# A change to a kernel

A Trainium2 kernel in raw Bass. Each change is traced through the code before it is run; then its result is given, and at the end why.

## The inputs

From the reference program:

~~~python
kernel_name = 'mk_adj_resnorm_d1_adj_r2_546442'
_drawn_inputs = setup_inputs
def setup_inputs(seed: int=0):
    np.random.seed(seed)
    _w = jnp.asarray
    def _rec_inputs():
        import jax
        import jax.numpy as jnp
        _gk = jax.random.key(seed)
        x = 7.22e-05 + 1 * jax.random.normal(jax.random.fold_in(_gk, 1), (16, 512, 256), jnp.float32)
        _w = (1.0 + jnp.arange(512, dtype=jnp.float32)) ** (-0.5)
        _w = _w / _w.mean()
        _pij = jnp.clip(0.0078125 * _w[:, None] * _w[None, :], 0.0, 1.0)
        _a = jax.random.uniform(jax.random.fold_in(_gk, 2), (512, 512)) < _pij
        _a = jnp.logical_or(_a, jnp.swapaxes(_a, -1, -2))
        _a = jnp.logical_or(_a, jnp.eye(512, dtype=bool))
        _af = _a.astype(jnp.float32)
        _af = _af * jax.random.uniform(jax.random.fold_in(_gk, 3), (512, 512), jnp.float32, 0.05, 0.00390622)
        adj = _af
        return (x, adj)
    x, adj = _rec_inputs()
    def _L0_gnn_setup():
        import jax, jax.numpy as jnp
        import numpy as np
        B, N, D, T = (64, 128, 256, 3)
        def _lin(v, W, b):
            return jnp.einsum('...i,oi->...o', v, W) + b
        key = jax.random.key(seed)
        ks = jax.random.split(key, 12)
        s2 = 1.0 / np.sqrt(2 * D)
        s1 = 1.0 / np.sqrt(D)
        return {'x': jax.random.normal(ks[0], (B, N, D), jnp.float32), 'in_mat': jax.random.uniform(ks[1], (N, N), jnp.float32) / N, 'out_mat': jax.random.uniform(ks[2], (N, N), jnp.float32) / N, 'w3_w': jax.random.normal(ks[3], (D, 2 * D), jnp.float32) * s2, 'w3_b': jnp.zeros((D,), jnp.float32), 'u3_w': jax.random.normal(ks[4], (D, D), jnp.float32) * s1, 'u3_b': jnp.zeros((D,), jnp.float32), 'w4_w': jax.random.normal(ks[5], (D, 2 * D), jnp.float32) * s2, 'w4_b': jnp.zeros((D,), jnp.float32), 'w5_w': jax.random.normal(ks[6], (D, 2 * D), jnp.float32) * s2, 'w5_b': jnp.zeros((D,), jnp.float32), 'u5_w': jax.random.normal(ks[7], (D, D), jnp.float32) * s1, 'u5_b': jnp.zeros((D,), jnp.float32)}
    _L0_gnn_all = _L0_gnn_setup()
    _L0_gnn_in = {k: v for k, v in _L0_gnn_all.items() if k in ('w3_w', 'w3_b', 'u3_w', 'u3_b', 'w4_w', 'w4_b', 'w5_w', 'w5_b', 'u5_w', 'u5_b')}
    del _L0_gnn_all
    return {'x': x, 'adj': adj, 'L0_gnn_w3_w': _L0_gnn_in['w3_w'], 'L0_gnn_w3_b': _L0_gnn_in['w3_b'], 'L0_gnn_u3_w': _L0_gnn_in['u3_w'], 'L0_gnn_u3_b': _L0_gnn_in['u3_b'], 'L0_gnn_w4_w': _L0_gnn_in['w4_w'], 'L0_gnn_w4_b': _L0_gnn_in['w4_b'], 'L0_gnn_w5_w': _L0_gnn_in['w5_w'], 'L0_gnn_w5_b': _L0_gnn_in['w5_b'], 'L0_gnn_u5_w': _L0_gnn_in['u5_w'], 'L0_gnn_u5_b': _L0_gnn_in['u5_b']}
def setup_inputs(seed=0):
    import zlib
    import numpy as np
    out = dict(_drawn_inputs(seed))
    spreads = {'L0_gnn_w3_b': (0.0, 0.46),
     'L0_gnn_u3_b': (0.0, 0.406),
     'L0_gnn_w4_b': (0.0, 0.8),
     'L0_gnn_w5_b': (0.0, 0.1),
     'L0_gnn_u5_b': (0.0, 0.1)}
    factors = {'L0_gnn_w3_w': 2.889, 'L0_gnn_w4_w': 7.03}
    for name, (base, spread) in spreads.items():
        noise = np.random.default_rng([zlib.crc32(name.encode()), seed]).standard_normal(out[name].shape)
        drawn = base * np.exp(spread * noise) if base else spread * noise
        out[name] = jnp.asarray(drawn.astype(out[name].dtype))
    for name, factor in factors.items():
        out[name] = (out[name] * factor).astype(out[name].dtype)
    return out
~~~

## The kernel

This version passes the check below. Parts that the changes do not touch are left out, as marked.

~~~python
from contextlib import ExitStack
import concourse.bass as bass
from concourse import mybir
P = 128
F32 = mybir.dt.float32
F32R = mybir.dt.float32r
ALU = mybir.AluOpType
ACT = mybir.ActivationFunctionType
STEPS = 3
EPS = 1e-5
WARM_PRODUCTS = 9
def gated_graph_resnorm(nc, B, N, D, x, x_t, adj_t, u3_t, w4_t, w3_t, w5_t, u5_t, biases, out):
    C = N // P
    K = D // P
    PAIRS = B // 2
    UNITS = 2 * STEPS
    Q = P // 32
    E = 32
    QF = C * D // Q
    HALVES = 2
    HN = N // HALVES
    CH = C // HALVES
    PRODUCTS = 7
    COMBINED = 4
    SNAPS = 3
    PLAIN = 2
    A11, A12, A22, A21, S1, S2, S3, S4 = range(4 + COMBINED)
    H11, H21, T1, H22, T2, T3, T4 = range(3 + COMBINED)
    assert N == 512 and K == 2 and C * D == K * N
    with ExitStack() as ctx:
        def sb(name, shape, dt=F32):
            return ctx.enter_context(nc.sbuf_tensor(name, shape, dt))
        def sem(name):
            return ctx.enter_context(nc.semaphore(name))
        ps_agg = ctx.enter_context(nc.psum_tensor("ps_agg", [P, K, N], F32))
        ps_r = ctx.enter_context(nc.psum_tensor("ps_r", [P, K, N], F32))
        ps_x = ctx.enter_context(nc.psum_tensor("ps_x", [P, K, N], F32))
        ps_v = ctx.enter_context(nc.psum_tensor("ps_v", [P, K, N], F32))
# ... lines 39 to 62 left out
        h_blocks = sb("h_blocks", [P, Q, K * C * E])
# ... lines 64 to 103 left out
        square_summed = sem("square_summed")
        snap_ready = sem("snap_ready")
        product_done = sem("product_done")
        r_done = sem("r_done")
        z_done = sem("z_done")
        v_done = sem("v_done")
        a_head_ready = sem("a_head_ready")
        a_rest_ready = sem("a_rest_ready")
        r_ready = sem("r_ready")
        rh_ready = sem("rh_ready")
        rh_head_ready = sem("rh_head_ready")
        rh_rest_ready = sem("rh_rest_ready")
        z_ready = sem("z_ready")
        v_ready = sem("v_ready")
        v_minus_h = sem("v_minus_h")
        v_times_z = sem("v_times_z")
        h_ready = sem("h_ready")
        blocks_ready = sem("blocks_ready")
        hn_sent = sem("hn_sent")
        hn_copied = sem("hn_copied")
        y_ready = sem("y_ready")
        stats_ready = sem("stats_ready")
        moments_ready = sem("moments_ready")
        eps_added = sem("eps_added")
        rstd_ready = sem("rstd_ready")
        out_ready = sem("out_ready")
        hn_moved_last = sem("hn_moved_last")
# ... lines 131 to 135 left out
        last_eps_added = sem("last_eps_added")
        last_rstd_ready = sem("last_rstd_ready")
        xt_dram = x_t.rearrange("b (k p) n -> b p k n", p=P)
        adj_dram = adj_t.rearrange("(p c) n -> p c n", c=C)
        LAST = UNITS * PAIRS - 1
        COPIED = [(q, (q + step) % Q) for step in (0, 2) for q in range(Q)]
        SENT = [(q, (q + step) % Q) for step in (1, 3) for q in range(Q)]
        LAST_SENT, LAST_COPIED = SENT[:len(SENT) // 2], COPIED[:len(COPIED) // 2]
        LAST_MOVED = SENT[len(SENT) // 2:] + COPIED[len(COPIED) // 2:]
        def block_move(q, j):
            return hn[E * j:E * (j + 1), q, :], h_blocks[E * q:E * (q + 1), j, :]
        def half_cols(half):
            return slice(half * HN, (half + 1) * HN)
        kept = xt[:, 0, :, :]
        zh = hn_sums[:, :, :, :].rearrange("p (k s) c d -> p k (s c d)", k=K)
        def square(t, k, half):
            return t[:, k, half_cols(half)]
        chain, pair_sum, alone = ps_agg[:, 0, 0:HN], ps_agg[:, 1, 0:HN], ps_x[:, 0, 0:HN]
        snaps = [square(rh, 0, 0), square(rh, 0, 1), square(rh, 1, 0)]
        def products_before(u):
            return PRODUCTS * (u - PLAIN)
        def snaps_before(u):
            return SNAPS * (u - PLAIN)
        def plain(t, c):
            slots = slice(A11, A21 + 1, A21 - A11) if c < CH else slice(A12, A22 + 1, A22 - A12)
            return t[:, slots, c % CH, :]
        def rows(pair, parity):
            return x_all[:, bass.ds(2 * pair + parity, 1), :].rearrange("p b f -> p (b f)")
        moved_rows = hn[:, :, :].rearrange("p q f -> p (q f)")
        def node_rows(whole, k, chunks):
            return whole.rearrange("p (k f c e) -> p k c f e", k=K, c=C, e=E)[:, k, chunks, :, :]
        def rows_of(t, slots):
            return t[:, slots, :, :].rearrange("p s c (f e) -> p (s c) f e", e=E)
# ... lines 169 to 193 left out
            def unit(i, k_unit, first_pair=False, last_pair=False):
                final = last_pair and k_unit == UNITS - 1
                if not (first_pair and k_unit == 0):
                    send(UNITS * i + k_unit, LAST_SENT if final else SENT)
                if k_unit in (1, 2) and not last_pair:
                    load_next(i, k_unit - 1)
                if k_unit in (3, 5) and not first_pair:
                    store(i - 1, k_unit // 4)
# ... lines 202 to 264 left out
        def _(pe):
            def product(acc, lhs_head, lhs_rest, rhs_head, rhs_rest, first, last=False, joins=False):
                nc.tensor.matmul(acc, lhs_head, rhs_head, start=first, stop=False, skip_group_check=joins)
                nc.tensor.matmul(acc, lhs_head, rhs_rest, start=False, stop=False, skip_group_check=joins)
                return nc.tensor.matmul(acc, lhs_rest, rhs_head, start=False, stop=last, skip_group_check=joins)
# ... lines 270 to 274 left out
            def plain_aggregation(u, setup):
# ... lines 276 to 284 left out
                for k in range(K):
# ... lines 286 to 293 left out
                    last.then_inc(agg_done, 1)
            def block_product(u, acc, a, h, split, joins=False):
                pe.wait_ge(hn_head_ready, 4 * u + split)
                for c in range(CH):
                    nc.tensor.matmul(acc, hn_head[:, h, c, :], adj_head[:, a, c, :], start=c == 0 and not joins,
                                     stop=False, skip_group_check=joins)
                    nc.tensor.matmul(acc, hn_head[:, h, c, :], adj_rest[:, a, c, :], start=False, stop=False,
                                     skip_group_check=joins)
                pe.wait_ge(hn_rest_ready, 4 * u + split)
                for c in range(CH):
                    last = nc.tensor.matmul(acc, hn_rest[:, h, c, :], adj_head[:, a, c, :], start=False,
                                            stop=c == CH - 1, skip_group_check=joins)
                last.then_inc(product_done, 1)
            def block_aggregation(u, parity):
                if isinstance(u, int) and u == PLAIN:
                    pe.wait_ge(adj_sums_head_ready, 2)
                    pe.wait_ge(adj_sums_rest_ready, 2)
                block_product(u, chain, A11, H11, 1)
                block_product(u, pair_sum, S1, T1, 2)
                block_product(u, alone, A12, H21, 1)
                pe.wait_ge(snap_ready, snaps_before(u) + 1)
                block_product(u, chain, S2, T2, 2, joins=True)
                pe.wait_ge(ht_head_ready, 2 * u + 2)
                pe.wait_ge(ht_rest_ready, 2 * u + 2)
                pe.wait_ge(r_ready, 2 * u)
                state_products(parity, 0, 4)
                pe.wait_ge(snap_ready, snaps_before(u) + 2)
                block_product(u, chain, S3, T3, 3, joins=True)
                state_products(parity, 4, 8)
                pe.wait_ge(snap_ready, snaps_before(u) + 3)
                block_product(u, chain, A22, T4, 3, joins=True)
                pe.wait_ge(square_summed, snaps_before(u) + 2)
                block_product(u, pair_sum, S4, H22, 4, joins=True)
                state_products(parity, 8, 12)
            def state_products(parity, start, stop):
                for n in range(start, stop):
                    o, k, part = n // 6, n // 3 % K, n % 3
                    weights, state = (w_rest if part == 2 else w_head)["u3"], ht_rest if part == 1 else ht_head
                    nc.tensor.matmul(ps_r[:, o, :], weights[:, k, o * P:(o + 1) * P], state[:, parity, k, :],
                                     start=n % 6 == 0, stop=n % 6 == 5)
            def weigh(w, acc, head, rest, k, o, first=False, last=False, joins=False, nodes=slice(0, N)):
                cols = slice(o * P, (o + 1) * P)
                return product(acc[:, o, nodes], w_head[w][:, k, cols], w_rest[w][:, k, cols],
                               head[:, k, nodes], rest[:, k, nodes], first, last, joins)
            def update_gate(u):
                for k in range(K):
                    pe.wait_ge(a_head_ready, 4 * u + 3 + k)
                    pe.wait_ge(a_rest_ready, 4 * u + 3 + k)
                    for o in range(K):
                        last = weigh("w3", ps_r, a_head, a_rest, k, o, last=k == K - 1, joins=True)
                        if k == K - 1:
                            last.then_inc(z_done, 1)
            def reset_gate(u):
                for o in range(K):
                    pe.wait_ge(z_ready, 2 * u + o + 1)
                    for k in range(K):
                        last = weigh("w4", ps_r, a_head, a_rest, k, o, last=k == K - 1, joins=True)
                    last.then_inc(r_done, 1)
            def last_candidate(u):
# ... lines 353 to 356 left out
                for half in range(HALVES):
                    for k in range(K):
                        if half == 0:
                            pe.wait_ge(rh_head_ready, 2 * u + k + 1)
                            pe.wait_ge(rh_rest_ready, 2 * u + k + 1)
                        for o in range(K):
                            last = weigh("u5", ps_last[half], rh_head, rh_rest, k, o, last=k == K - 1,
                                         nodes=half_cols(half))
                            if k == K - 1:
                                last.then_inc(v_done, 1)
            def unit(i, k_unit, final=False):
                u = UNITS * i + k_unit
                parity = k_unit % 2
                first_pair = isinstance(i, int) and i == 0
                setup = very_first = first_pair and k_unit == 0
                if first_pair and k_unit < PLAIN:
                    plain_aggregation(u, setup)
                    pe.wait_ge(ht_head_ready, 2 * u + 2)
                    pe.wait_ge(ht_rest_ready, 2 * u + 2)
                    if setup:
                        pe.wait_ge(w_head_ready, 1)
                        pe.wait_ge(w_rest_ready, 1)
                    else:
                        pe.wait_ge(r_ready, 2 * u)
                    state_products(parity, 0, 12)
                else:
                    block_aggregation(u, parity)
                if setup:
                    pe.wait_ge(w_head_ready, 2)
                    pe.wait_ge(w_rest_ready, 2)
                update_gate(u)
                if setup:
                    pe.wait_ge(w_head_ready, 3)
                    pe.wait_ge(w_rest_ready, 3)
                reset_gate(u)
                if setup:
                    pe.wait_ge(w_head_ready, 4)
                    pe.wait_ge(w_rest_ready, 4)
                else:
                    pe.wait_ge(v_ready, 2 * u)
                if final:
                    last_candidate(u)
                    return
                for o in range(K):
                    for k in range(K):
                        weigh("w5", ps_v, a_head, a_rest, k, o, first=k == 0)
                if setup:
                    pe.wait_ge(w_head_ready, 5)
                    pe.wait_ge(w_rest_ready, 5)
                for k in range(K):
                    pe.wait_ge(rh_head_ready, 2 * u + k + 1)
                    pe.wait_ge(rh_rest_ready, 2 * u + k + 1)
                    for o in range(K):
                        last = weigh("u5", ps_v, rh_head, rh_rest, k, o, last=k == K - 1)
                        if k == K - 1:
                            last.then_inc(v_done, 1)
            pe.wait_ge(warm_ready, 1)
            for _ in range(WARM_PRODUCTS):
                nc.tensor.matmul(ps_v[:, 0, :], a_head[:, 0, 0:P], a_head[:, 0, :], start=True, stop=True)
            for k_unit in range(UNITS):
                unit(0, k_unit)
            with pe.Fori(1, PAIRS - 1) as i:
# ... lines 419 to 430 left out
        def _(act):
            def weight_head(w):
                n = names.index(w)
                if halves[w] == 2:
                    act.wait_ge(w_summed, n)
                else:
                    act.wait_ge(w_landed[w], 16)
                nc.scalar.copy(w_head[w][:, :, :], w_raw[w][:, 0, :, :]).then_inc(w_head_ready, 1)
            def candidate(u):
                for o in range(K):
                    act.wait_ge(v_done, 2 * u - 1 + o)
                    nc.scalar.activation(v[:, o, :], ps_v[:, o, :], ACT.Tanh, bias=bias[:, 2, o:o + 1]
                                         ).then_inc(v_ready, 1)
            def aggregation_head(u, k):
                act.wait_ge(agg_done, 2 * u + k + 1)
                nc.scalar.copy(a_head[:, k, :], ps_agg[:, k, :]).then_inc(a_head_ready, 2)
            def snap(u, n, done):
                act.wait_ge(product_done, products_before(u) + done)
                nc.scalar.copy(snaps[n], chain).then_inc(snap_ready, 1)
            def square_head(u, k, half, summed):
                act.wait_ge(square_summed, snaps_before(u) + summed)
                nc.scalar.copy(square(a_head, k, half), square(r, k, half)).then_inc(a_head_ready, 1)
            def chain_head(u, k, half):
                act.wait_ge(product_done, products_before(u) + PRODUCTS - 1)
                nc.scalar.copy(square(a_head, k, half), chain).then_inc(a_head_ready, 1)
            def state_head(u, parity, k):
                act.wait_ge(h_ready, 2 * u - 1 + k)
                nc.scalar.copy(ht_head[:, parity, k, :], ht[:, parity, k, :]).then_inc(ht_head_ready, 1)
            def split_x_t(pair, parity):
                act.wait_ge(xt_landed[parity], 16 * (pair + 1))
                nc.scalar.copy(ht_head[:, parity, :, :], xt[:, parity, :, :]).then_inc(ht_head_ready, 2)
            def sums_head(part):
                act.wait_ge(adj_summed, 4)
                nc.scalar.copy(adj_head[:, S1 + 2 * part:S1 + 2 * part + 2, :, :],
                               adj_sums[:, 2 * part:2 * part + 2, :, :]).then_inc(adj_sums_head_ready, 1)
            def nodes_landed(u, pair, parity, ended):
                if ended:
                    act.wait_ge(x_landed[parity], 16 * (pair + 1))
                else:
                    act.wait_ge(hn_sent, 16 * len(SENT) * u)
                    act.wait_ge(hn_copied, u)
            def first_nodes_head(whole):
                nc.scalar.copy(rows_of(hn_head, slice(H11, H21 + 1)), node_rows(whole, 0, slice(0, C))
                               ).then_inc(hn_head_ready, 1)
            def sums_of_nodes_head(u, slots, part, summed):
                act.wait_ge(hn_summed, 3 * (u - 1) + summed)
                nc.scalar.copy(hn_head[:, slots, :, :], hn_sums[:, part, :, :]).then_inc(hn_head_ready, 1)
            def last_nodes_head(whole):
                nc.scalar.copy(rows_of(hn_head, slice(H22, H22 + 1)), node_rows(whole, 1, slice(CH, C))
                               ).then_inc(hn_head_ready, 1)
            def copy_blocks(u, blocks, n, count):
                if n == 0:
                    act.wait_ge(blocks_ready, u)
                for q, j in blocks[n:n + count]:
                    last = nc.scalar.copy(*block_move(q, j))
                if n + count == len(blocks):
                    last.then_inc(hn_copied, 1)
            def gate(u, o):
                act.wait_ge(z_done, 2 * u + o + 1)
                nc.scalar.activation(z[:, o, :], ps_r[:, o, :], ACT.Sigmoid, bias=bias[:, 0, o:o + 1]
                                     ).then_inc(z_ready, 1)
            def unit(i, k_unit, last_pair=False):
                u = UNITS * i + k_unit
                other = 1 - k_unit % 2
                very_first = isinstance(i, int) and i == 0 and k_unit == 0
                ended = k_unit in (0, UNITS - 1)
                following = not (last_pair and k_unit == UNITS - 1)
                pair = i if k_unit == 0 else i + 1
                final = last_pair and k_unit == UNITS - 1
                copied = LAST_COPIED if final else COPIED
                if not very_first:
                    candidate(u)
                if isinstance(u, int) and u < PLAIN:
                    aggregation_head(u, 0)
                    if not ended:
                        for k in range(K):
                            state_head(u, other, k)
                    aggregation_head(u, 1)
                    if not very_first:
                        copy_blocks(u, copied, 0, 7)
                        for part in range(2):
                            sums_head(part)
                else:
                    snap(u, 0, 1)
                    if not ended:
                        state_head(u, other, 0)
                    snap(u, 1, 4)
                    if not ended:
                        state_head(u, other, 1)
                    elif following:
                        split_x_t(pair, other)
                    square_head(u, 0, 0, 1)
                    snap(u, 2, 5)
                    copy_blocks(u, copied, 0, 1)
                    square_head(u, 1, 1, 2)
                    copy_blocks(u, copied, 1, 1)
                    chain_head(u, 0, 1)
                    copy_blocks(u, copied, 2, 2)
                    square_head(u, 1, 0, 3)
                    if not final:
                        copy_blocks(u, copied, 4, 3)
                for o in range(K):
                    gate(u, o)
                    if very_first and o == 0:
                        weight_head("w4")
                    elif o == 0 and not very_first and not final:
                        copy_blocks(u, copied, 7, 1)
                for o in range(K):
                    act.wait_ge(r_done, 2 * u + o + 1)
                    nc.scalar.activation(r[:, o, :], ps_r[:, o, :], ACT.Sigmoid, bias=bias[:, 1, o:o + 1]
                                         ).then_inc(r_ready, 1)
                    if very_first and o == 0:
                        weight_head("w5")
                    elif o == 0 and not final:
                        whole = rows(pair, other) if ended else moved_rows
                        nodes_landed(u, pair, other, ended)
                        first_nodes_head(whole)
                for k in range(K):
                    act.wait_ge(rh_ready, 2 * u + k + 1)
                    nc.scalar.copy(rh_head[:, k, :], rh[:, k, :]).then_inc(rh_head_ready, 1)
                if very_first:
                    weight_head("u5")
                    split_x_t(pair, other)
                elif not final:
                    sums_of_nodes_head(u, slice(T1, T2 + 1, T2 - T1), slice(0, 2), 2)
                    sums_of_nodes_head(u, slice(T3, T4 + 1), slice(2, 4), 3)
                    last_nodes_head(whole)
            act.wait_ge(zero_ready, 1)
            nc.scalar.activation(table_use[:, :], zero[:, :], ACT.Sigmoid)
            for c in range(C):
                act.wait_ge(adj_landed[c], 16)
                nc.scalar.copy(plain(adj_head, c), adj_raw[:, c, :].rearrange("p (a n) -> p a n", n=HN)
                               ).then_inc(adj_head_ready, 1)
            split_x_t(0, 0)
            weight_head("u3")
            weight_head("w3")
            act.wait_ge(bias_ready, 3)
            for k_unit in range(UNITS):
                unit(0, k_unit)
            with act.Fori(1, PAIRS - 1) as i:
                for k_unit in range(UNITS):
                    unit(i, k_unit)
            for k_unit in range(UNITS):
                unit(PAIRS - 1, k_unit, last_pair=True)
            for half in range(HALVES):
                for o in range(K):
                    act.wait_ge(v_done, 2 * LAST + K * half + o + 1)
                    nc.scalar.activation(v[:, o, half_cols(half)], ps_last[half][:, o, half_cols(half)], ACT.Tanh,
                                         bias=bias[:, 2, o:o + 1]).then_inc(v_ready, 1)
        @block.vector
        def _(dve):
            def rest(out_, whole, head):
                return nc.vector.tensor_tensor(out_, whole, head.bitcast(F32), ALU.subtract)
            def aggregation_rest(u, k):
                dve.wait_ge(a_head_ready, 4 * u + 2 * k + 2)
                rest(a_rest[:, k, :], ps_agg[:, k, :], a_head[:, k, :]).then_inc(a_rest_ready, 2)
            def square_sum(u, k, half, acc, done, n):
                dve.wait_ge(product_done, products_before(u) + done)
                dve.wait_ge(snap_ready, snaps_before(u) + n + 1)
                nc.vector.tensor_tensor(square(r, k, half), snaps[n], acc, ALU.add).then_inc(square_summed, 1)
            def square_rest(u, k, half, whole, n):
                dve.wait_ge(a_head_ready, 4 * u + n)
                rest(square(a_rest, k, half), whole, square(a_head, k, half)).then_inc(a_rest_ready, 1)
            def state_rest(u, parity, k):
                dve.wait_ge(ht_head_ready, 2 * u + 3 + k)
                rest(ht_rest[:, parity, k, :], ht[:, parity, k, :], ht_head[:, parity, k, :]).then_inc(ht_rest_ready, 1)
            def split_x_t(pair, parity):
                dve.wait_ge(ht_head_ready, 2 * (UNITS * pair + parity + 1))
                rest(ht_rest[:, parity, :, :], xt[:, parity, :, :], ht_head[:, parity, :, :]
                     ).then_inc(ht_rest_ready, 2)
            def plain_nodes(t, k):
                return rows_of(t, slice(CH * k, CH * (k + 1)))
            def x_head(pair, parity):
                dve.wait_ge(x_landed[parity], 16 * (pair + 1))
                for k in range(K):
                    nc.vector.tensor_scalar(plain_nodes(hn_head, k), node_rows(rows(pair, parity), k, slice(0, C)),
                                            1.0, None, ALU.mult).then_inc(hn_head_ready, 2)
            def x_rest(pair, parity):
                dve.wait_ge(hn_head_ready, 4 * (UNITS * pair + parity + 1))
                for k in range(K):
                    rest(plain_nodes(hn_rest, k), node_rows(rows(pair, parity), k, slice(0, C)), plain_nodes(hn_head, k)
                         ).then_inc(hn_rest_ready, 2)
            def sum_view(n):
                return hn_sums[:, n, :, :].rearrange("p c (f e) -> p c f e", e=E)
# ... lines 615 to 619 left out
            def second_sum_of_nodes(u, whole):
                dve.wait_ge(hn_summed, 3 * (u - 1) + 1)
                nc.vector.tensor_tensor(sum_view(1), node_rows(whole, 1, slice(CH, C)), sum_view(0), ALU.subtract
                                        ).then_inc(hn_summed, 1)
            def third_sum_of_nodes(u, whole):
                dve.wait_ge(hn_summed, 3 * (u - 1) + 2)
                nc.vector.tensor_tensor(sum_view(3), node_rows(whole, 0, slice(CH, C)), sum_view(1), ALU.subtract
                                        ).then_inc(hn_summed, 1)
            def first_nodes_rest(u, whole):
                dve.wait_ge(hn_head_ready, 4 * (u + 1) + 1)
                first = slice(H11, H21 + 1)
                rest(rows_of(hn_rest, first), node_rows(whole, 0, slice(0, C)), rows_of(hn_head, first)
                     ).then_inc(hn_rest_ready, 1)
            def sums_of_nodes_rest(u, slots, part, n):
                dve.wait_ge(hn_head_ready, 4 * (u + 1) + n)
                rest(hn_rest[:, slots, :, :], hn_sums[:, part, :, :], hn_head[:, slots, :, :]).then_inc(hn_rest_ready, 1)
            def last_nodes_rest(u, whole):
                dve.wait_ge(hn_head_ready, 4 * (u + 1) + 4)
                last = slice(H22, H22 + 1)
                rest(rows_of(hn_rest, last), node_rows(whole, 1, slice(CH, C)), rows_of(hn_head, last)
                     ).then_inc(hn_rest_ready, 1)
            def adjacency_sums():
                quarter = [[adj_raw[:, CH * m:CH * (m + 1), half_cols(n)] for m in range(2)] for n in range(2)]
                nc.vector.tensor_tensor(adj_sums[:, 0, :, :], quarter[1][0], quarter[1][1], ALU.add).then_inc(adj_summed, 1)
                nc.vector.tensor_tensor(adj_sums[:, 2, :, :], quarter[0][0], quarter[1][0], ALU.subtract
                                        ).then_inc(adj_summed, 1)
                dve.wait_ge(adj_summed, 1)
                nc.vector.tensor_tensor(adj_sums[:, 1, :, :], adj_sums[:, 0, :, :], quarter[0][0], ALU.subtract
                                        ).then_inc(adj_summed, 1)
                dve.wait_ge(adj_summed, 3)
                nc.vector.tensor_tensor(adj_sums[:, 3, :, :], quarter[0][1], adj_sums[:, 1, :, :], ALU.subtract
                                        ).then_inc(adj_summed, 1)
            def sums_rest(part):
                dve.wait_ge(adj_sums_head_ready, part + 1)
                slots, sums = slice(S1 + 2 * part, S1 + 2 * part + 2), slice(2 * part, 2 * part + 2)
                rest(adj_rest[:, slots, :, :], adj_sums[:, sums, :, :], adj_head[:, slots, :, :]
                     ).then_inc(adj_sums_rest_ready, 1)
            def hn_moved(u):
                if isinstance(u, int) and u == LAST:
                    dve.wait_ge(hn_moved_last, 1)
                    dve.wait_ge(hn_sent, 16 * (len(SENT) * (LAST - 1) + len(LAST_SENT)))
                else:
                    dve.wait_ge(hn_sent, 16 * len(SENT) * u)
                dve.wait_ge(hn_copied, u)
            def adjacency_rest(c):
                dve.wait_ge(adj_head_ready, c + 1)
                rest(plain(adj_rest, c), adj_raw[:, c, :].rearrange("p (a n) -> p a n", n=HN), plain(adj_head, c)
                     ).then_inc(adj_rest_ready, 1)
            def weight_sum(w):
                dve.wait_ge(w_landed[w], 16)
                nc.vector.tensor_tensor(w_raw[w][:, 0, :, :], w_raw[w][:, 0, :, :], w_raw[w][:, 1, :, :],
                                        ALU.add).then_inc(w4_summed if w == "w4" else w_summed, 1)
            def weight_difference():
                dve.wait_ge(w4_summed, 1)
                nc.vector.tensor_tensor(w_raw["w4"][:, 0, :, :], w_raw["w4"][:, 0, :, :], w_raw["w3"][:, 0, :, :],
                                        ALU.subtract).then_inc(w_summed, 1)
            def weight_rest(w):
                n = names.index(w)
                dve.wait_ge(w_head_ready, n + 1)
                rest(w_rest[w][:, :, :], w_raw[w][:, 0, :, :], w_head[w][:, :, :]).then_inc(w_rest_ready, 1)
            def less_state(u, o, h):
                dve.wait_ge(v_ready, 2 * u - 1 + o)
                nc.vector.tensor_tensor(v[:, o, :], v[:, o, :], h[:, o, :], ALU.subtract).then_inc(v_minus_h, 1)
            def times_z(u, o):
                dve.wait_ge(v_minus_h, 2 * u - 1 + o)
                dve.wait_ge(z_ready, 2 * u - 1 + o)
                nc.vector.tensor_tensor(v[:, o, :], v[:, o, :], z[:, o, :], ALU.mult).then_inc(v_times_z, 1)
            def plus_state(u, o, h, parity):
                dve.wait_ge(v_times_z, 2 * u - 1 + o)
                nc.vector.tensor_tensor(ht[:, parity, o, :], v[:, o, :], h[:, o, :], ALU.add).then_inc(h_ready, 1)
            def new_state(u, h, parity):
                less_state(u, 0, h)
                times_z(u, 0)
                less_state(u, 1, h)
                plus_state(u, 0, h, parity)
                times_z(u, 1)
                plus_state(u, 1, h, parity)
            def transpose_blocks(u, parity):
                dve.wait_ge(h_ready, 2 * u)
                nc.vector.transpose(h_blocks[:, :, :].rearrange("p j (f e) -> p j f e", e=E),
                                    ht[:, parity, :, :].rearrange("p k n -> p (k n)")
                                    .rearrange("p (f j i) -> p j f i", j=Q, i=E)).then_inc(blocks_ready, 1)
            def chunk(y, c):
                return y.rearrange("p (f c e) -> p f c e", c=C, e=E)[:, :, c, :]
            def residual(u, pair, parity):
                y = rows(pair, parity)
                hn_moved(u)
                nc.vector.tensor_tensor(y, hn[:, :, :].rearrange("p q f -> p (q f)"), y, ALU.add).then_inc(y_ready, 1)
# ... lines 708 to 717 left out
            def normalise(pair, parity):
                y = rows(pair, parity)
                dve.wait_ge(rstd_ready, 2 * pair + parity + 1)
                for c in range(C):
                    last = nc.vector.tensor_scalar(chunk(y, c), chunk(y, c), mean_var[:, parity, c, 0:1],
                                                   rstd[:, parity, c:c + 1], ALU.subtract, ALU.mult)
                last.then_inc(out_ready, 1)
            def state(k_unit):
                return xt[:, k_unit % 2, :, :] if k_unit < 2 else ht[:, k_unit % 2, :, :]
            def reset_state(u, k, h):
                dve.wait_ge(r_ready, 2 * u + k + 1)
                nc.vector.tensor_tensor(rh[:, k, :], r[:, k, :], h[:, k, :], ALU.mult).then_inc(rh_ready, 1)
            def reset_rest(u, k):
                dve.wait_ge(rh_head_ready, 2 * u + k + 1)
                rest(rh_rest[:, k, :], rh[:, k, :], rh_head[:, k, :]).then_inc(rh_rest_ready, 1)
# ... lines 733 to 787 left out
            def unit(i, k_unit, last_pair=False):
# ... lines 789 to 792 left out
                ended = k_unit in (0, UNITS - 1)
                following = not (last_pair and k_unit == UNITS - 1)
                pair = i if k_unit == 0 else i + 1
                h_before = state((k_unit - 1) % UNITS)
                final = last_pair and k_unit == UNITS - 1
                if not very_first:
                    new_state(u, h_before, other)
                if isinstance(u, int) and u < PLAIN:
                    aggregation_rest(u, 0)
                    if not very_first:
                        transpose_blocks(u, other)
                    aggregation_rest(u, 1)
                else:
                    square_sum(u, 0, 0, alone, 3, 0)
                    transpose_blocks(u, other)
                    square_sum(u, 1, 1, pair_sum, 5, 2)
                    square_rest(u, 0, 0, square(r, 0, 0), 1)
                    square_rest(u, 1, 1, square(r, 1, 1), 2)
                    square_rest(u, 0, 1, chain, 3)
                    square_sum(u, 1, 0, pair_sum, PRODUCTS, 1)
                    square_rest(u, 1, 0, square(r, 1, 0), 4)
                measured = k_unit in (1, 3) and not first_pair
                if measured:
                    dve.wait_ge(y_ready, 2 * i - 1 + k_unit // 2)
                if not ended:
                    for k in range(K):
                        state_rest(u, other, k)
# ... lines 820 to 824 left out
                    return
                if very_first:
                    weight_sum("w4")
                    weight_difference()
                    weight_rest("w4")
                    weight_sum("w5")
                    reset_state(u, 0, h)
                    weight_rest("w5")
                    reset_state(u, 1, h)
                    for k in range(K):
                        reset_rest(u, k)
                    weight_rest("u5")
                    x_head(pair, other)
                    x_rest(pair, other)
                    split_x_t(pair, other)
                    adjacency_sums()
                    return
                if isinstance(u, int) and u < PLAIN:
                    for part in range(2):
                        sums_rest(part)
                if measured:
                    statistics(i - 1, k_unit // 2)
                if k_unit in (2, 4) and not first_pair:
                    normalise(i - 1, k_unit // 4)
                whole = rows(pair, other) if ended else moved_rows
                if ended:
                    dve.wait_ge(x_landed[other], 16 * (pair + 1))
                else:
                    hn_moved(u)
                first_sums_of_nodes(whole)
                if measured:
                    dve.wait_ge(stats_ready, 2 * i - 1 + k_unit // 2)
                reset_state(u, 0, h)
                if measured:
                    moments(k_unit // 2)
                second_sum_of_nodes(u, whole)
                reset_state(u, 1, h)
                reset_rest(u, 0)
                third_sum_of_nodes(u, whole)
                reset_rest(u, 1)
                first_nodes_rest(u, whole)
                sums_of_nodes_rest(u, slice(T1, T2 + 1, T2 - T1), slice(0, 2), 2)
                sums_of_nodes_rest(u, slice(T3, T4 + 1), slice(2, 4), 3)
                last_nodes_rest(u, whole)
                if ended:
                    residual(u, i if k_unit else i - 1, other)
            nc.vector.memset(zero[:, :], 0.0).then_inc(zero_ready, 1)
            nc.vector.memset(a_head[:, 0, :].bitcast(mybir.dt.uint32), 0).then_inc(warm_ready, 1)
            adjacency_rest(0)
            x_head(0, 0)
# ... lines 875 to 877 left out
            split_x_t(0, 0)
            dve.wait_ge(bias_landed, 16)
            for n, (b, c) in enumerate(((0, 1), (2, 1), (3, 4))):
                nc.vector.tensor_tensor(bias[:, n, :], bias_raw[:, b, :], bias_raw[:, c, :], ALU.add
                                        ).then_inc(bias_ready, 1)
            weight_rest("u3")
            weight_sum("w3")
            weight_rest("w3")
            for k_unit in range(UNITS):
                unit(0, k_unit)
            with dve.Fori(1, PAIRS - 1) as i:
                for k_unit in range(UNITS):
                    unit(i, k_unit)
            for k_unit in range(UNITS):
                unit(PAIRS - 1, k_unit, last_pair=True)
def kernel(x, adj, L0_gnn_w3_w, L0_gnn_w3_b, L0_gnn_u3_w, L0_gnn_u3_b, L0_gnn_w4_w, L0_gnn_w4_b,
# ... lines 894 to 897 left out
    B, N, D = x.shape
    C, K, Q, E = N // P, D // P, P // 32, 32
    x, adj = np.asarray(x), np.asarray(adj)
    def weights(w):
        w = np.asarray(w)
        return np.ascontiguousarray(w.T.reshape(-1, P, D).transpose(1, 0, 2).reshape(P, -1))
    def aggregation_weights(w):
        w = np.asarray(w)
        return weights(w.reshape(D, -1, K, Q, E).transpose(0, 1, 3, 2, 4).reshape(D, -1))
# ... lines 907 to 920 left out
    args = [nc.dram_tensor(f"in_{n}", a.shape, F32, kind="ExternalInput").ap() for n, a in arrays.items()]
    args.append(nc.dram_tensor("out", (B, P, C * D), F32, kind="ExternalOutput").ap())
# ... lines 923 to 928 left out
~~~

## The check

Each version is built for the chip and then run in the instruction-level simulator with its race detector on. The run must end, and the outputs must be finite and agree with the reference within bounds. A version can fail by a data race, a semaphore race, a deadlock, NaN or inf, wrong values, a read of memory that it has not written, or a refusal by the build. The simulator fills memory that was never written with NaN and refuses most reads of bytes that still belong to an earlier tile.

## Change 1, to the kernel above

~~~diff
--- before.py
+++ after.py
@@ -121,6 +121,7 @@
         blocks_ready = sem("blocks_ready")
         hn_sent = sem("hn_sent")
         hn_copied = sem("hn_copied")
+        hn_placed = sem("hn_placed")
         y_ready = sem("y_ready")
         stats_ready = sem("stats_ready")
         moments_ready = sem("moments_ready")
@@ -139,6 +140,7 @@
         adj_dram = adj_t.rearrange("(p c) n -> p c n", c=C)
         LAST = UNITS * PAIRS - 1
         COPIED = [(q, (q + step) % Q) for step in (0, 2) for q in range(Q)]
+        PLACED = 3
         SENT = [(q, (q + step) % Q) for step in (1, 3) for q in range(Q)]
         LAST_SENT, LAST_COPIED = SENT[:len(SENT) // 2], COPIED[:len(COPIED) // 2]
         LAST_MOVED = SENT[len(SENT) // 2:] + COPIED[len(COPIED) // 2:]
@@ -310,21 +312,21 @@
                     pe.wait_ge(adj_sums_rest_ready, 2)
                 block_product(u, chain, A11, H11, 1)
                 block_product(u, pair_sum, S1, T1, 2)
-                block_product(u, alone, A12, H21, 1)
                 pe.wait_ge(snap_ready, snaps_before(u) + 1)
                 block_product(u, chain, S2, T2, 2, joins=True)
+                block_product(u, alone, A12, H21, 1)
+                pe.wait_ge(snap_ready, snaps_before(u) + 2)
+                block_product(u, chain, S3, T3, 3, joins=True)
                 pe.wait_ge(ht_head_ready, 2 * u + 2)
                 pe.wait_ge(ht_rest_ready, 2 * u + 2)
                 pe.wait_ge(r_ready, 2 * u)
                 state_products(parity, 0, 4)
-                pe.wait_ge(snap_ready, snaps_before(u) + 2)
-                block_product(u, chain, S3, T3, 3, joins=True)
-                state_products(parity, 4, 8)
                 pe.wait_ge(snap_ready, snaps_before(u) + 3)
                 block_product(u, chain, A22, T4, 3, joins=True)
-                pe.wait_ge(square_summed, snaps_before(u) + 2)
+                state_products(parity, 4, 6)
+                pe.wait_ge(square_summed, snaps_before(u) + 1)
                 block_product(u, pair_sum, S4, H22, 4, joins=True)
-                state_products(parity, 8, 12)
+                state_products(parity, 6, 12)
             def state_products(parity, start, stop):
                 for n in range(start, stop):
                     o, k, part = n // 6, n // 3 % K, n % 3
@@ -336,13 +338,13 @@
                 return product(acc[:, o, nodes], w_head[w][:, k, cols], w_rest[w][:, k, cols],
                                head[:, k, nodes], rest[:, k, nodes], first, last, joins)
             def update_gate(u):
-                for k in range(K):
-                    pe.wait_ge(a_head_ready, 4 * u + 3 + k)
-                    pe.wait_ge(a_rest_ready, 4 * u + 3 + k)
-                    for o in range(K):
+                for o in range(K):
+                    for k in range(K):
+                        if o == 0:
+                            pe.wait_ge(a_head_ready, 4 * u + 2 * k + 2)
+                            pe.wait_ge(a_rest_ready, 4 * u + 2 * k + 2)
                         last = weigh("w3", ps_r, a_head, a_rest, k, o, last=k == K - 1, joins=True)
-                        if k == K - 1:
-                            last.then_inc(z_done, 1)
+                    last.then_inc(z_done, 1)
             def reset_gate(u):
                 for o in range(K):
                     pe.wait_ge(z_ready, 2 * u + o + 1)
@@ -403,13 +405,13 @@
                 if setup:
                     pe.wait_ge(w_head_ready, 5)
                     pe.wait_ge(w_rest_ready, 5)
-                for k in range(K):
-                    pe.wait_ge(rh_head_ready, 2 * u + k + 1)
-                    pe.wait_ge(rh_rest_ready, 2 * u + k + 1)
-                    for o in range(K):
+                for o in range(K):
+                    for k in range(K):
+                        if o == 0:
+                            pe.wait_ge(rh_head_ready, 2 * u + k + 1)
+                            pe.wait_ge(rh_rest_ready, 2 * u + k + 1)
                         last = weigh("u5", ps_v, rh_head, rh_rest, k, o, last=k == K - 1)
-                        if k == K - 1:
-                            last.then_inc(v_done, 1)
+                    last.then_inc(v_done, 1)
             pe.wait_ge(warm_ready, 1)
             for _ in range(WARM_PRODUCTS):
                 nc.tensor.matmul(ps_v[:, 0, :], a_head[:, 0, 0:P], a_head[:, 0, :], start=True, stop=True)
@@ -469,6 +471,7 @@
                 else:
                     act.wait_ge(hn_sent, 16 * len(SENT) * u)
                     act.wait_ge(hn_copied, u)
+                    act.wait_ge(hn_placed, u)
             def first_nodes_head(whole):
                 nc.scalar.copy(rows_of(hn_head, slice(H11, H21 + 1)), node_rows(whole, 0, slice(0, C))
                                ).then_inc(hn_head_ready, 1)
@@ -497,7 +500,7 @@
                 following = not (last_pair and k_unit == UNITS - 1)
                 pair = i if k_unit == 0 else i + 1
                 final = last_pair and k_unit == UNITS - 1
-                copied = LAST_COPIED if final else COPIED
+                copied = LAST_COPIED if final else COPIED[PLACED:]
                 if not very_first:
                     candidate(u)
                 if isinstance(u, int) and u < PLAIN:
@@ -506,42 +509,37 @@
                         for k in range(K):
                             state_head(u, other, k)
                     aggregation_head(u, 1)
-                    if not very_first:
-                        copy_blocks(u, copied, 0, 7)
-                        for part in range(2):
-                            sums_head(part)
+                    if very_first:
+                        for w in ("w3", "w4", "w5"):
+                            weight_head(w)
+                    else:
+                        copy_blocks(u, copied, 0, 3)
                 else:
                     snap(u, 0, 1)
+                    snap(u, 1, 3)
                     if not ended:
                         state_head(u, other, 0)
-                    snap(u, 1, 4)
+                    elif following:
+                        split_x_t(pair, other)
+                    snap(u, 2, 5)
                     if not ended:
                         state_head(u, other, 1)
-                    elif following:
-                        split_x_t(pair, other)
-                    square_head(u, 0, 0, 1)
-                    snap(u, 2, 5)
-                    copy_blocks(u, copied, 0, 1)
-                    square_head(u, 1, 1, 2)
-                    copy_blocks(u, copied, 1, 1)
                     chain_head(u, 0, 1)
-                    copy_blocks(u, copied, 2, 2)
+                    square_head(u, 0, 0, 2)
+                    square_head(u, 1, 1, 1)
                     square_head(u, 1, 0, 3)
-                    if not final:
-                        copy_blocks(u, copied, 4, 3)
+                    copy_blocks(u, copied, 0, 3)
                 for o in range(K):
                     gate(u, o)
-                    if very_first and o == 0:
-                        weight_head("w4")
-                    elif o == 0 and not very_first and not final:
-                        copy_blocks(u, copied, 7, 1)
+                    if final and o == 0:
+                        copy_blocks(u, copied, 3, 1)
+                    elif not very_first and not final:
+                        copy_blocks(u, copied, 3 + o, 1)
                 for o in range(K):
                     act.wait_ge(r_done, 2 * u + o + 1)
                     nc.scalar.activation(r[:, o, :], ps_r[:, o, :], ACT.Sigmoid, bias=bias[:, 1, o:o + 1]
                                          ).then_inc(r_ready, 1)
-                    if very_first and o == 0:
-                        weight_head("w5")
-                    elif o == 0 and not final:
+                    if o == 0 and not very_first and not final:
                         whole = rows(pair, other) if ended else moved_rows
                         nodes_landed(u, pair, other, ended)
                         first_nodes_head(whole)
@@ -551,6 +549,8 @@
                 if very_first:
                     weight_head("u5")
                     split_x_t(pair, other)
+                    for part in range(2):
+                        sums_head(part)
                 elif not final:
                     sums_of_nodes_head(u, slice(T1, T2 + 1, T2 - T1), slice(0, 2), 2)
                     sums_of_nodes_head(u, slice(T3, T4 + 1), slice(2, 4), 3)
@@ -563,7 +563,6 @@
                                ).then_inc(adj_head_ready, 1)
             split_x_t(0, 0)
             weight_head("u3")
-            weight_head("w3")
             act.wait_ge(bias_ready, 3)
             for k_unit in range(UNITS):
                 unit(0, k_unit)
@@ -660,7 +659,13 @@
                     dve.wait_ge(hn_sent, 16 * (len(SENT) * (LAST - 1) + len(LAST_SENT)))
                 else:
                     dve.wait_ge(hn_sent, 16 * len(SENT) * u)
+                    dve.wait_ge(hn_placed, u)
                 dve.wait_ge(hn_copied, u)
+            def place_blocks(u):
+                dve.wait_ge(blocks_ready, u)
+                for q, j in COPIED[:PLACED]:
+                    last = nc.vector.tensor_copy(*block_move(q, j))
+                last.then_inc(hn_placed, 1)
             def adjacency_rest(c):
                 dve.wait_ge(adj_head_ready, c + 1)
                 rest(plain(adj_rest, c), adj_raw[:, c, :].rearrange("p (a n) -> p a n", n=HN), plain(adj_head, c)
@@ -687,9 +692,11 @@
             def plus_state(u, o, h, parity):
                 dve.wait_ge(v_times_z, 2 * u - 1 + o)
                 nc.vector.tensor_tensor(ht[:, parity, o, :], v[:, o, :], h[:, o, :], ALU.add).then_inc(h_ready, 1)
-            def new_state(u, h, parity):
+            def new_state(u, h, parity, whole=None):
                 less_state(u, 0, h)
                 times_z(u, 0)
+                if whole is not None:
+                    last_nodes_rest(u - 1, whole)
                 less_state(u, 1, h)
                 plus_state(u, 0, h, parity)
                 times_z(u, 1)
@@ -796,20 +803,26 @@
                 h_before = state((k_unit - 1) % UNITS)
                 final = last_pair and k_unit == UNITS - 1
                 if not very_first:
-                    new_state(u, h_before, other)
+                    split_last = not (isinstance(u, int) and u < PLAIN)
+                    source = moved_rows if 1 < k_unit else rows(i, parity)
+                    new_state(u, h_before, other, source if split_last else None)
                 if isinstance(u, int) and u < PLAIN:
                     aggregation_rest(u, 0)
-                    if not very_first:
+                    if very_first:
+                        weight_sum("w3")
+                    aggregation_rest(u, 1)
+                    if very_first:
+                        weight_rest("w3")
+                    else:
                         transpose_blocks(u, other)
-                    aggregation_rest(u, 1)
                 else:
-                    square_sum(u, 0, 0, alone, 3, 0)
                     transpose_blocks(u, other)
                     square_sum(u, 1, 1, pair_sum, 5, 2)
-                    square_rest(u, 0, 0, square(r, 0, 0), 1)
-                    square_rest(u, 1, 1, square(r, 1, 1), 2)
-                    square_rest(u, 0, 1, chain, 3)
+                    square_sum(u, 0, 0, alone, 4, 0)
+                    square_rest(u, 0, 1, chain, 1)
+                    square_rest(u, 0, 0, square(r, 0, 0), 2)
                     square_sum(u, 1, 0, pair_sum, PRODUCTS, 1)
+                    square_rest(u, 1, 1, square(r, 1, 1), 3)
                     square_rest(u, 1, 0, square(r, 1, 0), 4)
                 measured = k_unit in (1, 3) and not first_pair
                 if measured:
@@ -828,16 +841,16 @@
                     weight_difference()
                     weight_rest("w4")
                     weight_sum("w5")
-                    reset_state(u, 0, h)
                     weight_rest("w5")
-                    reset_state(u, 1, h)
+                    adjacency_sums()
+                    for k in range(K):
+                        reset_state(u, k, h)
                     for k in range(K):
                         reset_rest(u, k)
                     weight_rest("u5")
                     x_head(pair, other)
                     x_rest(pair, other)
                     split_x_t(pair, other)
-                    adjacency_sums()
                     return
                 if isinstance(u, int) and u < PLAIN:
                     for part in range(2):
@@ -847,6 +860,7 @@
                 if k_unit in (2, 4) and not first_pair:
                     normalise(i - 1, k_unit // 4)
                 whole = rows(pair, other) if ended else moved_rows
+                place_blocks(u)
                 if ended:
                     dve.wait_ge(x_landed[other], 16 * (pair + 1))
                 else:
@@ -860,12 +874,11 @@
                 second_sum_of_nodes(u, whole)
                 reset_state(u, 1, h)
                 reset_rest(u, 0)
+                reset_rest(u, 1)
                 third_sum_of_nodes(u, whole)
-                reset_rest(u, 1)
                 first_nodes_rest(u, whole)
                 sums_of_nodes_rest(u, slice(T1, T2 + 1, T2 - T1), slice(0, 2), 2)
                 sums_of_nodes_rest(u, slice(T3, T4 + 1), slice(2, 4), 3)
-                last_nodes_rest(u, whole)
                 if ended:
                     residual(u, i if k_unit else i - 1, other)
             nc.vector.memset(zero[:, :], 0.0).then_inc(zero_ready, 1)
@@ -881,8 +894,6 @@
                 nc.vector.tensor_tensor(bias[:, n, :], bias_raw[:, b, :], bias_raw[:, c, :], ALU.add
                                         ).then_inc(bias_ready, 1)
             weight_rest("u3")
-            weight_sum("w3")
-            weight_rest("w3")
             for k_unit in range(UNITS):
                 unit(0, k_unit)
             with dve.Fori(1, PAIRS - 1) as i:
~~~

### Trace

1. Hunks in order, as reading only.
- New semaphore `hn_placed`; constant `PLACED = 3`.
- PE `block_aggregation`: order becomes A11, S1, S2, A12 (`alone`), S3, states 0-4, A22, states 4-6, S4, states 6-12; S4 waits `square_summed` +1.
- `update_gate` and the `u5` products: `o` outermost, `z_done`/`v_done` once per `o`; gate waits become 4u+2 and 4u+4.
- ACT: `nodes_landed` also waits `hn_placed`; `copied` is `COPIED[3:]`; snaps, heads and copies reordered; w3, w4, w5 heads after the two aggregation heads of unit 0; `sums_head` moves to the end of unit 0.
- DVE: `place_blocks`; `last_nodes_rest(u - 1)` inside `new_state`; square sums and rests reordered; w3 work moved into unit 0; `adjacency_sums` earlier; `reset_rest(u, 1)` before the third sum.

2. Product numbering. `product_done` per unit is now A11=1, S1=2, S2=3, A12=4, S3=5, A22=6, S4=7. ACT uses `snap(u, 0, 1)`, `snap(u, 1, 3)`, `snap(u, 2, 5)`, and `chain_head` at 6. PE waits for snaps 1, 2, 3 before S2, S3, A22. For u=2 these are products 1, 3, 5, 6 and snap values 1, 2, 3; for u=3 products 8, 10, 12, 13 and snap values 4, 5, 6. Every snap holds the same partial sum as before.

3. Can S4 overwrite `pair_sum` too soon? The first `square_summed` increment is now `square_sum(u, 1, 1, pair_sum, 5, 2)`, the one reader of `pair_sum` that must precede S4. `pe.wait_ge(square_summed, snaps_before(u) + 1)` names that increment. The second is `alone` at product 4, and its writer is done by then. The third waits for all 7 products and `snaps[1]`. Closed.

4. PSUM banks. `chain` is `ps_agg` bank 0, `pair_sum` bank 1, `alone` a `ps_x` bank. A snap of `chain` overlaps at most A12 in `ps_x`. A22 starts after snap 3. DVE reads `chain` in `square_rest(u, 0, 1, chain, 1)` only after `a_head_ready` 4u+1, given by ACT's `chain_head` after its own read. The Trainium skill's PSUM page forbids two engines in one bank and quadrant, reads included; that wait separates ACT and DVE. DVE reads `pair_sum` while PE writes bank 0 or `ps_r`. Next unit's A11 lies behind `a_rest_ready` 4u+4.

5. Do head and rest numbers agree? ACT heads: (0,1) chain =1, (0,0)=2 after sum 2, (1,1)=3 after sum 1, (1,0)=4 after sum 3. DVE rests use 1, 2, 3, 4 for those squares. `update_gate` with k=0 waits 4u+2 on both: exactly the two k=0 squares. k=1 waits 4u+4. In plain units each head and rest adds 2, so u=1 gives 6 and 8, equal to the waits.

6. Output loops. With `o` outer, `z_done` 2u+1 says `ps_r` bank 0 is complete, while PE goes on in bank 1. `gate(u, 0)` reads bank 0; reset products into it wait `z_ready` 2u+1. In `ps_v`, `v_done` 2u+1 follows both k waits, so `candidate(u+1)`'s threshold 2(u+1)-1 is the same number. The next `w5` start waits `v_ready`. Accumulation flags are unchanged: one start per bank, the rest join.

7. State products. n=0..3, 4..5, 6..11 cover all twelve, starts at 0 and 6. Only order around the block products changes, in other banks.

8. Is `copy_blocks` signalled once? Normal list: 5 entries, calls (0,3), (3,1), (4,1); 4+1=5 increments. Final list: 4 entries, calls (0,3) and (3,1); 4 increments. Unit 1 uses (0,3) then 3+o. So `hn_copied` is u after unit u, LAST at the end.

9. `place_blocks`. `COPIED[:3]` is (0,0), (1,1), (2,2): output and input both start at partition 32q, fp32 SBUF on DVE. It waits `blocks_ready` u, so the transpose is complete. The remaining five pairs go to ACT, no block missing or double. `hn_placed` is 1 at u=1 and u generally; the final unit returns before it and `hn_moved(LAST)` does not wait for it, since `LAST_COPIED` still holds pairs 0-3.

10. Does the next transpose overwrite `h_blocks` before the moves end? Non-ended units call `hn_moved(u)` before the node sums; ended units call it in `residual`. Both now include `hn_placed` u.

11. The deferred rest of H22, checked for source. At k_unit=0 of pair i, the previous unit was k_unit 5 with `whole = rows(i, 0)`; the new source is `rows(i, parity)` = `rows(i, 0)`. At k_unit=1 the previous was `rows(i, 1)`; parity is 1. At 2..5 the previous is 1..4, `moved_rows`. For u=2 the source is `hn` of unit 1. For u=1 it is skipped, and `x_rest` of unit 0 gave all four increments. The binding of `parity` in the DVE `unit` lies in partly left out lines; no guess is made.

12. Could that source change before the late read? In ended units `residual` writes `rows(i-1, 1)` at k_unit 0 and `rows(i, 0)` at k_unit 5, where the pending source is `rows(i, 1)` or `rows(i+1, 0)`. `hn` is rewritten after `blocks_ready` u, and `transpose_blocks(u)` stands behind `new_state` and waits `h_ready` 2u. `send` is partly left out. ACT's own read of `hn` in `last_nodes_head` precedes `candidate(u)`, which feeds that chain by `v_ready`.

13. Counter and cycle for the deferred rest. It waits `hn_head_ready` 4(u-1+1)+4 = 4u+4; ACT gives this before `candidate(u)`, which `less_state(u, 0, h)` has already waited for. `hn_rest_ready` stays in order: for u=2 it is 11 after unit 1, then 12, the value S4 waits for (4*2+4). A11 wants 9, T1 and T2 want 10, T3/T4 11. No wait in `new_state` depends on S4. PE's old read of H22 in `hn_rest` ended before the u-1 gates.

14. Circular waits in the middle unit. ACT snap 3 comes after `state_head(u, other, 0)`, which needs `h_ready` 2u-1 from `plus_state(0)`; DVE reaches it without PE's unit u products. DVE `hn_moved(u)` needs ACT's copy after gate 1, hence `z_done` 2u+2, hence `a_rest_ready` 4u+4, all issued earlier on DVE. ACT `nodes_landed` needs `place_blocks(u)`, which stands before `hn_moved`. `reset_rest(u, 1)` needs rh heads, which ACT gives without the third sum. No cycle.

15. Unit 0 weights. ACT's w3 head needs `w_summed`; DVE runs `weight_sum("w3")` after `aggregation_rest(u, 0)`, then `aggregation_rest(u, 1)`, then the w3 rest. ACT's w4 head needs the difference, issued next. DVE's w4 rest needs that head, then sums w5, then needs the w5 head. None wait for a gate. PE waits w 2, 3, 4 as before. The difference reads the w3 sum behind `w_head_ready` 2, which implies `w_summed`.

16. `adjacency_sums` reads `adj_raw`, whose landing ACT's heads established; ACT's `sums_head` waits `adj_summed` 4 before reading. `sums_rest` in unit 1 waits `adj_sums_head_ready`. PE needs both at u=2. The buffer declarations are left out.

17. Snaps in `rh`: `snap(u, 0, 1)` overwrites after `candidate(u)`, whose `v_done` follows all `u5` products, which waited `rh_rest_ready` for both k. `reset_state` writes `rh` only after the square sums in DVE order, behind `r_ready`.

18. No fault stands. The riskiest new access is the late `last_nodes_rest(u - 1)` read of `hn`, closed by `blocks_ready` coming from a transpose that waits `h_ready` 2u after it. The remaining doubt is in lines left out. The forecast is a pass.

Verdict before the run: it passes the check (chance of passing: 87 in 100).

### Result

The version passed the check. It also gave the right result on a Trainium2 chip.

## Why change 1 passed

A near version failed with a data race:

~~~text
RaceCondition: Single-core race (core 0)
READ(h_blocks) without proper synchronization with prior op WRITE(h_blocks) which is DVE instruction #47, but this READ is only synchronized with DVE instructions through #44.
Prior Instruction I-4119 : DVE StreamTranspose wait:S[h_ready]>=2 out=[dt.float32@h_blocks_set:[[1024, 128], [1, 1024]]] in=[dt.float32@ht_set:[[2048, 128], [32, 4], [128, 8], [1, 32]]]  update:S[blocks_ready]++1
Current Instruction I-4128 : DVE TensorCopy out=[dt.float32@hn_set:[[1024, 32], [1, 256]]] in=[dt.float32@h_blocks_set:[[1024, 32], [1, 256]]] 
~~~

From that version to this one:

~~~diff
--- before.py
+++ after.py
@@ -662,5 +662,6 @@
                     dve.wait_ge(hn_placed, u)
                 dve.wait_ge(hn_copied, u)
-            def place_blocks():
+            def place_blocks(u):
+                dve.wait_ge(blocks_ready, u)
                 for q, j in COPIED[:PLACED]:
                     last = nc.vector.tensor_copy(*block_move(q, j))
@@ -860,5 +861,5 @@
                     normalise(i - 1, k_unit // 4)
                 whole = rows(pair, other) if ended else moved_rows
-                place_blocks()
+                place_blocks(u)
                 if ended:
                     dve.wait_ge(x_landed[other], 16 * (pair + 1))
~~~

The easiest place to break was the move of three block copies from ACT to DVE. `transpose_blocks` writes `h_blocks` on DVE, and `place_blocks(u)` reads it on the same engine. Queue order alone does not protect that read: the Trainium skill's VectorE page says the DRAIN does not make a same-engine read-after-write safe. The line that does is `dve.wait_ge(blocks_ready, u)`, since the transpose increments `blocks_ready` once per unit from unit 1.

The near version called `place_blocks()` without that wait. Its message names the pair: StreamTranspose I-4119, DVE instruction #47, writes `h_blocks`, and TensorCopy I-4128 reads it, synchronized with DVE only through #44. The transpose's `wait:S[h_ready]>=2` fits u=1, where the added wait asks for 1. In the kernel before the change, every copy that ACT made in `copy_blocks` stood behind `act.wait_ge(blocks_ready, u)`.

The other side also holds. `last.then_inc(hn_placed, 1)` is awaited by `hn_moved` and `nodes_landed` before `hn` is read. The regrouped PSUM work holds because S4 waits for the first `square_summed` of its unit, now the sum that reads `pair_sum`. The reported run shows this version right on the chip; the near version on a chip is not run.

The trace in hindsight. The forecast was right. Step 9 decided it: it quotes the `blocks_ready` wait before the DVE copies and finds all eight pairs moved once. The final step ranks the late `last_nodes_rest` read as riskier; the near run failed at the copies.

Step 4 is false where it says "A snap of `chain` overlaps at most A12 in `ps_x`". Snap 1, after product 1, can overlap S1 in `ps_agg` bank 1, and snap 3, after product 5, can overlap state products in `ps_r`. None of these is `ps_agg` bank 0, which holds `chain`, so the conclusion stands.

Steps 11, 12 and 16 leaned on left-out lines: the binding of `parity`, `send` and the buffer declarations. The pass settles these doubts for the checked run.

To carry over. When copies move onto the engine that produced their input, check for a wait on the producer's semaphore before the first copy, because VectorE queue order does not make a same-engine read-after-write safe.
